# A change to a kernel

A Trainium2 kernel in raw Bass for eight cores. Each change is traced through the code before it is run; then its result is given, and at the end why.

## The inputs

From the reference program:

~~~python
kernel_name = 'mk_prb_d1_jaxref_1024_48b3e3'
def setup_inputs(seed: int = 0):
    np.random.seed(seed)
    _w = jnp.asarray
    def _L0_attn_setup():
        import jax, jax.numpy as jnp
        import numpy as np
        B, L, D, N = (2, 2048, 1024, 16)
        H = D // N
        THETA = 10000.0
        def apply_rope(x):
            l, h = (x.shape[-2], x.shape[-1])
            freqs = THETA ** (-jnp.arange(0, h, 2, dtype=jnp.float32) / h)
            ang = jnp.arange(l, dtype=jnp.float32)[:, None] * freqs
            cos, sin = (jnp.cos(ang), jnp.sin(ang))
            x_even = x[..., 0::2]
            x_odd = x[..., 1::2]
            out_even = cos * x_even - sin * x_odd
            out_odd = sin * x_even + cos * x_odd
            return jnp.stack((out_even, out_odd), axis=-1).reshape(x.shape)
        key = jax.random.key(seed)
        ks = jax.random.split(key, 9)
        s = 0.02
        return {'x': jax.random.normal(ks[0], (B, L, D), dtype=jnp.float32), 'Wq': jax.random.normal(ks[1], (D, D), dtype=jnp.float32) * s, 'bq': jax.random.normal(ks[2], (D,), dtype=jnp.float32) * s, 'Wk': jax.random.normal(ks[3], (D, D), dtype=jnp.float32) * s, 'bk': jax.random.normal(ks[4], (D,), dtype=jnp.float32) * s, 'Wv': jax.random.normal(ks[5], (D, D), dtype=jnp.float32) * s, 'bv': jax.random.normal(ks[6], (D,), dtype=jnp.float32) * s, 'Wo': jax.random.normal(ks[7], (D, D), dtype=jnp.float32) * s, 'bo': jax.random.normal(ks[8], (D,), dtype=jnp.float32) * s, 'scale': jnp.ones((1,), dtype=jnp.float32) * H ** (-0.5)}
    _L0_attn_in = _L0_attn_setup()
    def _L0_ffn_setup():
        import jax, jax.numpy as jnp
        import numpy as np
        THRESHOLD = 0.1
        key = jax.random.key(seed)
        k1, k2, k3 = jax.random.split(key, 3)
        B, S, D, E = (4, 4096, 1024, 8)
        inputs = jax.random.normal(k1, (B, S, D), dtype=jnp.float32)
        gate_w = jax.random.normal(k2, (D, E), dtype=jnp.float32) * 0.02
        gate_b = jnp.zeros((E,), dtype=jnp.float32)
        expert_w = jax.random.normal(k3, (E, D, D), dtype=jnp.float32) * 0.02
        expert_b = jnp.zeros((E, D), dtype=jnp.float32)
        return {'inputs': inputs, 'gate_w': gate_w, 'gate_b': gate_b, 'expert_w': expert_w, 'expert_b': expert_b}
    _L0_ffn_in = _L0_ffn_setup()
    _d = {
        "L0_attn_x": _L0_attn_in["x"],
        "L0_attn_Wq": _L0_attn_in["Wq"],
        "L0_attn_bq": _L0_attn_in["bq"],
        "L0_attn_Wk": _L0_attn_in["Wk"],
        "L0_attn_bk": _L0_attn_in["bk"],
        "L0_attn_Wv": _L0_attn_in["Wv"],
        "L0_attn_bv": _L0_attn_in["bv"],
        "L0_attn_Wo": _L0_attn_in["Wo"],
        "L0_attn_bo": _L0_attn_in["bo"],
        "L0_attn_scale": _L0_attn_in["scale"],
        "L0_ffn_gate_w": _L0_ffn_in["gate_w"],
        "L0_ffn_gate_b": _L0_ffn_in["gate_b"],
        "L0_ffn_expert_w": _L0_ffn_in["expert_w"],
        "L0_ffn_expert_b": _L0_ffn_in["expert_b"],
    }
    _x0 = _d["L0_attn_x"]
    _d["L0_attn_x"] = jax.random.normal(jax.random.fold_in(jax.random.key(seed), 1), (16, 2048, 1024), dtype=_x0.dtype)
    del _x0
    return _d
~~~

## The kernel

This version passes the check below. Parts that the changes do not touch are left out, as marked.

~~~python
import numpy as np
from contextlib import ExitStack
import concourse.bass as bass
import concourse.mybir as mybir
from concourse.bass_utils import run_bass_kernel_spmd
F32 = mybir.dt.float32
BF16 = mybir.dt.bfloat16
AF = mybir.ActivationFunctionType
ALU = mybir.AluOpType
AX = mybir.AxisListType
BC = 2
L = 2048
DM = 1024
NH = 16
HD = 64
NP = 8
NWIN = 4
NT = 16
NFC = 8
NQ = 4
NSLOT = 160
FILL = (10, 14)
LAG_V = 4
LAG_T = 2
LAG_W = 6
WIN0 = (0, 2, 6, 12)
def moment_slot(m):
    return {150: 0, 152: 1, 154: 2}.get(m)
def slot_list():
    return [(dc, win, ds) for dc in range(NP) for win in range(NWIN) for ds in range(2 * win + 2)]
def tail_steps(s):
    out = []
    lag = LAG_W if s == 0 else NT
    for k in range(NT + lag):
        if k < NT:
            out.append(("moe", 1, 7, k))
        if s == 0 and 0 <= k - LAG_T < NT:
            out.append(("ln", 0, 0, k - LAG_T))
        if k == lag - 1 and s == 0:
            out.append(("bv", 1, 0, 0))
        if 0 <= k - lag < NT:
            out.append(("wo", 1, 8, k - lag))
    if s == 0:
        for tt in range(NT):
            out.append(("v0", 0, 0, tt))
        out.append(("bv", 0, 0, 0))
    for tt in range(NT):
        out.append(("wo", 0, 8, tt))
    return out
def group_numbers():
    num = {}
    for s in range(BC):
        for icol in range(2):
            for e in range(8):
                if (icol, e) != (1, 7):
                    for tt in range(NT):
                        num[(s, icol, e, tt)] = len(num)
        for kind, icol, e, tt in tail_steps(s):
            if kind in ("moe", "wo"):
                num[(s, icol, e, tt)] = len(num)
    return num
def build_program():
    nc = bass.Bass("TRN2", target_bir_lowering=False, detect_race_conditions=False,
                   dynamic_dma_scratch_size=8192)
    def din(name, shape):
        return nc.dram_tensor(name, list(shape), F32, kind="ExternalInput").ap()
    x_d = din("x", (BC, L, DM))
    wqk_d = din("wqk", (4, 128, 4096))
    wv_d = din("wv", (2, 128, NFC * 512))
    wex_d = din("wex", (9, 2, 128, NFC * 512))
    gw_d = din("gw", (128, 64))
    bqk_d = din("bqk", (128, 16))
    bvz_d = din("bvz", (128, NFC * 9))
    ebx_d = din("ebx", (128, DM))
    gb_d = din("gb", (128, 128))
    ct_d = din("ct", (128, L))
    st_d = din("stb", (128, L))
    tri_d = din("tri", (128, 256))
# ... lines 79 to 82 left out
    out_d = nc.dram_tensor("out", [BC, L, DM], F32, kind="ExternalOutput").ap()
    part_d = nc.dram_tensor("part", [BC, L, 512], F32, kind="Internal").ap()
    rec_d = nc.dram_tensor("rec", [BC * NP, 2 * L], BF16, kind="Internal").ap()
    es = ExitStack()
    def sb(name, shape, dt):
        return es.enter_context(nc.sbuf_tensor("s_" + name, list(shape), dt))
    def sem(name):
        return es.enter_context(nc.semaphore(name))
    xnT = sb("xnT", (128, NFC * L), BF16)
    qo = sb("qo", (128, NP * L), BF16)
    kT = sb("kT", (128, NP * L), BF16)
    kTf = kT[:, :].bitcast(F32)
    qof = qo[:, :].bitcast(F32)
    vh = sb("vh", (128, NT * DM), BF16)
    R1 = sb("R1", (128, 8192), F32)
# ... lines 98 to 101 left out
    W = [sb("w0", (128, 4096), BF16), sb("w1", (128, 4096), BF16)]
    Z = sb("Z", (128, 8192), BF16)
    SM = Z[:, 6144:8192].bitcast(F32)
    XS = sb("XS", (128, 2048), F32)
    sqb = XS[:, :].bitcast(BF16)
    rb = sqb[:, 2048:4096]
    XT = sb("XT", (128, 2048), BF16)
# ... lines 109 to 115 left out
    e32 = sb("e32", (128, 32), BF16)
    bvz = sb("bvz", (128, NFC * 9), BF16)
    ones = sb("ones", (32, 128), BF16)
    one32 = sb("one32", (128, 32), BF16)
# ... lines 120 to 139 left out
    wcol = sb("wcol", (128, 128), F32)
    wbf = sb("wbf", (128, 128), BF16)
    RS = sb("RS", (128, 128), F32)
    RT = sb("RT", (128, 32), F32)
    RR = sb("RR", (128, 32), BF16)
    P = [es.enter_context(nc.psum_tensor("P%d" % i, [128, 512], F32)) for i in range(8)]
    OP, SP = P[6], P[7]
    AI = AF.Identity
    GN = group_numbers()
    SLOTS = slot_list()
    def pt(m, kp, h):
        o = ((m % 3) * 4 + kp * 2 + h) * 512
        return Z[:, o:o + 512]
    def x_tile(s, tt):
        if s == 0:
            src = kTf if tt < 8 else qof
            return src[:, (tt % 8) * 1024:(tt % 8 + 1) * 1024]
        if tt in (0, 9):
            return XS[:, 0:1024]
        return kTf[:, ((tt - 1) % 9) * 1024:((tt - 1) % 9 + 1) * 1024]
    def done_in(m):
        first = sum(FILL) * (m // 2) + (FILL[0] if m % 2 else 0)
        return range(first // 8, (first + FILL[m % 2]) // 8)
    s_id = sem("id")
    s_gw = sem("gw_")
    s_cb = sem("cb")
    s_cf = sem("cf")
    s_ms = sem("ms")
    s_wv = [sem("wv0"), sem("wv1")]
    s_w = [sem("wl0"), sem("wl1")]
    s_cs = sem("cs")
    s_x = [sem("x%d" % i) for i in range(NT)]
    s_bn = sem("bn")
    s_ag = sem("ag")
    s_ep = sem("ep")
    s_va = sem("va")
    s_rs = sem("rs")
    s_nm = sem("nm")
    s_xn = sem("xn")
    s_tp = sem("tp")
    s_xt = sem("xt")
    s_vp = sem("vp")
    s_ve = sem("ve")
    s_gl = sem("gl")
# ... lines 184 to 201 left out
    s_dg = sem("dg_")
    s_nb = sem("nb")
    s_ng = sem("ng")
    s_g = sem("g_")
    s_gx = sem("gx")
    s_wb = sem("wb")
    s_wt = sem("wt")
    s_wa = sem("wa")
    s_sc = sem("sc")
    s_ex = sem("ex")
    s_mk = sem("mk")
    s_av = sem("av")
    s_ob = sem("ob")
    s_sm = sem("sm")
    s_sd = [sem("sd0"), sem("sd1")]
    s_ra = sem("ra")
    s_rr = sem("rr")
    s_rd = sem("rd")
    s_rb = sem("rb_")
    s_on = sem("on")
    s_mo = sem("mo")
    s_ac = sem("ac")
    s_ax = [sem("ax%d" % i) for i in range(4)]
    s_ps = [sem("ps0"), sem("ps1")]
    s_pl = [sem("pl%d" % i) for i in range(4)]
    s_bz = sem("bz")
    s_eb = sem("eb")
    s_o1 = sem("o1")
    s_o0 = sem("o0")
    def half_no(s, t, qd, half):
        return ((s * 2 + t) * NQ + qd) * 2 + half
    def item_no(s, t, qd, win):
        return ((s * 2 + t) * NQ + qd) * NWIN + win
    def load_no(s, kind, icol, e):
        if kind == "qk":
            return s * 22 + e
        return s * 22 + (4 + icol * 8 + e if e < 8 else 21 - icol)
    def sent_to(w):
        n = w // 4
        return (n * 6 + (2, 0, 6, 0)[w % 4]) if w % 2 == 0 else n * 8 + (0, 4, 0, 8)[w % 4]
    def sum_rows(win):
        return ((0, 0), (0, 1)) if win == 0 else ((0, 0), (0, 1), (1, 0), (1, 1))
    def win_no(s, dc, win):
        return (s * NP + dc) * NWIN + win
    def tensor_program(t):
        def transposes(s, tt):
            n = s * NT + tt
            t.wait_ge(s_xn, n + 1)
            if n >= 2:
                t.wait_ge(s_xt, n - 1)
            bank = P[2 + tt % 2][:, :].bitcast(BF16)
            for fc in range(NFC):
                mm = t.transpose(bank[:, fc * 128:(fc + 1) * 128],
                                 XT[:, (tt % 2) * 1024 + fc * 128:(tt % 2) * 1024 + (fc + 1) * 128],
                                 idb[:, :])
            mm.then_inc(s_tp, 1)
        def v_group(s, half, tt):
            g = s * 32 + half * NT + tt
# ... lines 260 to 265 left out
            bank = P[4 + tt % 2]
            for fc in range(NFC):
                mm = t.matmul(bank[:, 0:512], xnT[:, fc * L + tt * 128: fc * L + (tt + 1) * 128],
                              Z[:, half * 4096 + fc * 512: half * 4096 + fc * 512 + 512],
                              start=(fc == 0), stop=(fc == NFC - 1))
            mm.then_inc(s_vp, 1)
        def gate(s, tt):
            if s > 0 and tt == 0:
                t.wait_ge(s_ob, win_no(s, 0, 0))
                t.wait_ge(s_sm, win_no(s, 0, 0))
            for fc in range(NFC):
                mm = t.matmul(P[7][:, tt * 8:(tt + 1) * 8],
                              xnT[:, fc * L + tt * 128: fc * L + (tt + 1) * 128],
                              gws[:, fc * 8:(fc + 1) * 8], start=(fc == 0), stop=(fc == NFC - 1))
            if tt == NT - 1:
                mm.then_inc(s_gl, 1)
        def stats(h):
            t.wait_ge(s_sq, h + 1)
            if h > 0:
                t.wait_ge(s_sr, h)
            o = (h % 2) * 2048
            for eo in range(2):
                for w2 in range(2):
                    mm = t.matmul(P[6][32 * w2:32 * w2 + 32, 0:512], e32[:, :],
                                  sqb[:, o + eo * 1024 + w2 * 512: o + eo * 1024 + w2 * 512 + 512],
                                  start=(eo == 0), stop=(eo == 1))
            mm.then_inc(s_sp, 1)
        def wait_weights(ld):
            t.wait_ge(s_w[ld % 2], 16 * (ld // 2 + 1))
        def group(s, icol, e, tt):
            g = GN[(s, icol, e, tt)]
            bank = P[g % 2]
            if tt == 0:
                wait_weights(load_no(s, "ex", icol, e))
            if g >= 2:
                t.wait_ge(s_ac, g - 1)
            wsl = W[load_no(s, "ex", icol, e) % 2]
            src = xnT if e < 8 else qo
            if e == 8:
                t.wait_ge(s_wa, 2 * (s + 1))
                t.wait_ge(s_eb, 2 - icol)
                t.matmul(bank[:, 0:512], aug[:, tt * 128:(tt + 1) * 128],
                         ebx[:, icol * 512:(icol + 1) * 512], start=True, stop=False)
                if icol == 1 and tt == 0:
                    t.wait_ge(s_on, NP * (s + 1))
            for fc in range(NFC):
                mm = t.matmul(bank[:, 0:512], src[:, fc * L + tt * 128: fc * L + (tt + 1) * 128],
                              wsl[:, fc * 512:(fc + 1) * 512],
                              start=(fc == 0 and e < 8), stop=(fc == NFC - 1))
                if fc == NFC - 1:
                    mm.then_inc(s_mo, 1)
                yield
        def experts(s):
            for icol in range(2):
                for e in range(8):
                    if (icol, e) != (1, 7):
                        for tt in range(NT):
                            yield from group(s, icol, e, tt)
        def scores(s, m):
            dc, win, ds = SLOTS[m]
            mg = s * NSLOT + m
            for kp in range(2):
                kc = ds * 2 + kp
                off = max(0, (kc - 4 * win) * 128)
                if mg > 0:
                    t.wait_ge(s_ex, 2 * (mg - 1) + kp + 1)
                for h in range(2):
                    mm = t.matmul(P[2 + kp * 2 + h][:, off:512],
                                  kT[h * 64:h * 64 + 64, dc * L + kc * 128: dc * L + (kc + 1) * 128],
                                  qo[h * 64:h * 64 + 64, dc * L + win * 512 + off: dc * L + (win + 1) * 512],
                                  start=True, stop=True)
                mm.then_inc(s_sc, 1)
        def values(s, m):
            dc, win, ds = SLOTS[m]
            mg = s * NSLOT + m
            if ds == 0 and win_no(s, dc, win) > 0:
                t.wait_ge(s_ob, win_no(s, dc, win))
                t.wait_ge(s_sm, win_no(s, dc, win))
            for kp in range(2):
                kc = ds * 2 + kp
                off = max(0, (kc - 4 * win) * 128)
                t.wait_ge(s_ex, 2 * mg + kp + 1)
                if kc >= 4 * win:
                    t.wait_ge(s_mk, win_no(s, dc, win) * 4 + kc - 4 * win + 1)
                vb = kc * DM + dc * 128
                for q in range(4):
                    t.matmul(OP[q * 32:q * 32 + 32, off:512], vh[:, vb + q * 32:vb + q * 32 + 32],
                             pt(m, kp, q // 2)[:, off:512], start=kc == 0, stop=kc == 4 * win + 3)
            for kp in range(2):
                kc = ds * 2 + kp
                off = max(0, (kc - 4 * win) * 128)
                for h in range(2):
                    r = h * 32 if win == 0 else kp * 64 + h * 32
                    mm = t.matmul(SP[r:r + 32, off:512], one32[:, :], pt(m, kp, h)[:, off:512],
                                  start=ds == 0 and (kp == 0 or win > 0),
                                  stop=ds == 2 * win + 1 and (kp == 1 or win > 0))
            last = ds == 2 * win + 1
            if last:
                mm.then_inc(s_av, 1)
        t.wait_ge(s_id, 16)
        for s in range(BC):
# ... lines 367 to 378 left out
            for tq in range(2):
                for qd in range(NQ):
                    ld = load_no(s, "qk", 0, tq * 2 + qd // 2)
                    if qd % 2 == 0:
                        wait_weights(ld)
                    for win in range(NWIN):
                        it = item_no(s, tq, qd, win)
                        b = (it % 2) * 2
                        if it >= 2:
                            t.wait_ge(s_t4, it - 1)
                        if s > 0 and tq == 0 and qd == 0:
                            t.wait_ge(s_ac, GN[(s - 1, 0, 8, NT - 1)] + 1)
                        for eo in range(2):
                            wo = ((qd % 2) * 2 + eo) * 1024
                            for fc in range(NFC):
                                mm = t.matmul(P[b + eo][:, 0:512],
                                              W[ld % 2][:, wo + fc * 128: wo + (fc + 1) * 128],
                                              xnT[:, fc * L + win * 512: fc * L + (win + 1) * 512],
                                              start=(fc == 0), stop=(fc == NFC - 1))
                            mm.then_inc(s_po if eo else s_pe, 1)
                        if win % 2 == 1:
                            h = half_no(s, tq, qd, win // 2)
                            if h > s * 16:
                                stats(h - 1)
            for tt in range(NT):
                v_group(s, 1, tt)
                if tt == 3:
                    stats(s * 16 + 15)
                if tt == 10:
                    t.wait_ge(s_dg, s + 1)
                    t.matmul(P[6][:, 0:16], ones[:, :], dg[:, :],
                             start=True, stop=True).then_inc(s_nb, 1)
                if tt == 13 or tt == 15:
                    r = (tt - 13) // 2
                    t.wait_ge(s_wb, s + 1)
                    t.wait_ge(s_ng, s + 1)
                    if r == 1:
                        t.wait_ge(s_wa, 2 * s + 1)
                    for k in range(8):
                        mm = t.transpose(P[6][:, :].bitcast(BF16)[0:8, k * 128:(k + 1) * 128],
                                         wbf[:, (r * 8 + k) * 8:(r * 8 + k) * 8 + 8], idb[:, :])
                    mm.then_inc(s_wt, 1)
            t.wait_ge(s_mv[0], 16 * 8 * 8 * (s + 1))
            t.wait_ge(s_mv[1], 16 * 8 * 8 * (s + 1))
            t.wait_ge(s_ng, s + 1)
            t.wait_ge(s_ve, 32 * (s + 1))
            t.wait_ge(s_t4, 32 * (s + 1))
            t.wait_ge(s_wa, 2 * (s + 1))
            fill = experts(s)
            for m in range(NSLOT):
                scores(s, m)
                if m % 2 == 0 and m > 0:
                    values(s, m - 2)
                    values(s, m - 1)
                for _ in range(FILL[m % 2]):
                    next(fill)
            values(s, NSLOT - 2)
            values(s, NSLOT - 1)
            for kind, icol, e, tt in tail_steps(s):
                if kind in ("moe", "wo"):
                    for _ in group(s, icol, e, tt):
                        pass
                elif kind == "ln":
                    if tt == 0:
                        t.wait_ge(s_ex, 2 * NSLOT * (s + 1))
                    transposes(s + 1, tt)
                elif kind == "v0":
                    t.wait_ge(s_xt, (s + 1) * NT + tt + 1)
                    v_group(s + 1, 0, tt)
                    gate(s + 1, tt)
                else:
                    wait_weights(load_no(s, "ex", icol, 8))
                    if icol == 1:
                        t.wait_ge(s_ob, win_no(s + 1, 0, 0))
                        t.wait_ge(s_sm, win_no(s + 1, 0, 0))
                    else:
                        t.wait_ge(s_eb, 1)
                    for fc in range(NFC):
                        mm = t.matmul(P[6][0:9, 0:512], bvz[:, fc * 9:(fc + 1) * 9],
                                      W[load_no(s, "ex", icol, 8) % 2][:, fc * 512:(fc + 1) * 512],
                                      start=(fc == 0), stop=(fc == NFC - 1))
                    mm.then_inc(s_bz, 1)
    def vector_program(v):
        def moments(s, tt):
            n = s * NT + tt
            xs = x_tile(s, tt)
            b = tt % 2
            v.wait_ge(s_x[tt], 16 * (s + 1))
            if s > 0 and tt == 0:
                v.wait_ge(s_nm, NT * s)
                v.wait_ge(s_rs, NT * s)
                v.wait_ge(s_xn, NT * s)
            v.bn_stats(st12[:, b * 12:b * 12 + 6], xs[:, 0:512])
            v.bn_stats(st12[:, b * 12 + 6:b * 12 + 12], xs[:, 512:1024]).then_inc(s_bn, 1)
            v.wait_ge(s_bn, n + 1)
            v.bn_aggr(mvar[:, tt * 2:tt * 2 + 2], st12[:, b * 12:b * 12 + 12]).then_inc(s_ag, 1)
            v.wait_ge(s_ag, n + 1)
            v.tensor_scalar(lr1[:, tt:tt + 1], mvar[:, tt * 2 + 1:tt * 2 + 2], 1e-5, None,
                            op0=ALU.add).then_inc(s_ep, 1)
            v.wait_ge(s_ep, n + 1)
            v.reciprocal(lr2[:, tt:tt + 1], lr1[:, tt:tt + 1]).then_inc(s_va, 1)
        def shift(s, tt):
            v.wait_ge(s_rs, s * NT + tt + 1)
            v.tensor_scalar(nmr[:, tt:tt + 1], mvar[:, tt * 2:tt * 2 + 1], rstd[:, tt:tt + 1], -1.0,
                            op0=ALU.mult, op1=ALU.mult).then_inc(s_nm, 1)
        def v_out(s, half, tt):
            v.wait_ge(s_vp, s * 32 + half * NT + tt + 1)
            o = tt * DM + half * 512
            v.tensor_copy(vh[:, o:o + 512], P[4 + tt % 2][:, 0:512]).then_inc(s_ve, 1)
        def stat_max(h):
            tq = h // 8 % 2
            col = tq * 8 + h % 8
            v.wait_ge(s_sp, h + 1)
            if h >= 16:
                v.wait_ge(s_m2, h // 16)
            v.reduce_max(stat[:, col:col + 1], P[6][0:64, 0:512], axis=AX.X).then_inc(s_sr, 1)
        def evict(s, icol, e, tt):
            g = GN[(s, icol, e, tt)]
            a = R1[:, tt * 512:(tt + 1) * 512]
            bank = P[g % 2]
            v.wait_ge(s_mo, g + 1)
            if e == 0:
                if tt % 4 == 0:
                    v.wait_ge(s_ax[tt // 4], 64 * (2 * s + icol + 1))
            elif e < 8 or icol == 1:
                v.wait_ge(s_ac, GN[(s, icol, e - 1, tt)] + 1)
            else:
                a = kTf[:, tt * 512:(tt + 1) * 512]
                if tt % 4 == 0:
                    v.wait_ge(s_pl[tt // 4], 64 * (s + 1))
            if e < 8:
                v.scalar_tensor_tensor(a, bank[:, 0:512], wcol[:, tt * 8 + e: tt * 8 + e + 1], a,
                                       op0=ALU.mult, op1=ALU.add).then_inc(s_ac, 1)
            else:
                v.tensor_tensor(a, a, bank[:, 0:512], op=ALU.add).then_inc(s_ac, 1)
        def sums(s, dc, win):
            w = win_no(s, dc, win)
            o = (w % 2) * 512
            v.wait_ge(s_av, w + 1)
            if w >= 2:
                v.wait_ge(s_sd[w % 2], 16 * sent_to(w - 2))
            n = 64 if win == 0 else 128
            v.tensor_copy(SM[0:n, o:o + 512], SP[0:n, 0:512]).then_inc(s_sm, 1)
        def recip(s, dc):
            w = win_no(s, dc, 3)
            p = s * NP + dc
            v.wait_ge(s_sd[0], 16 * sent_to(w - 1))
            v.wait_ge(s_sd[1], 16 * sent_to(w))
            c = (p % 2) * 64
            v.tensor_tensor(RT[:, :], RS[:, c:c + 32], RS[:, c + 32:c + 64], op=ALU.add).then_inc(s_ra, 1)
            v.wait_ge(s_ra, p + 1)
            if p > 0:
                v.wait_ge(s_rd, 16 * p)
            with nc.allow_low_precision(reason="reciprocal in f32 internally, one rounding"):
                v.reciprocal(RR[:, :], RT[:, :]).then_inc(s_rr, 1)
        def scale_out(s, dc):
            p = s * NP + dc
            v.wait_ge(s_rb, 32 * (p + 1))
            v.wait_ge(s_ob, win_no(s, dc, 3) + 1)
            o = qo[:, dc * L:(dc + 1) * L]
            v.tensor_tensor(o, o, rb, op=ALU.mult).then_inc(s_on, 1)
        def mask(s, m, kp):
            dc, win, ds = SLOTS[m]
            kc = ds * 2 + kp
            if kc >= 4 * win:
                off = (kc - 4 * win) * 128
                v.wait_ge(s_ex, 2 * (s * NSLOT + m) + kp + 1)
                o = ((m % 3) * 4 + kp * 2) * 512
                blk = Z[:, o:o + 1024].rearrange("p (h c) -> p h c", h=2)[:, :, off:off + 128]
                v.tensor_tensor(blk, blk, tri[:, :].rearrange("p (h c) -> p h c", h=2),
                                op=ALU.mult).then_inc(s_mk, 1)
# ... lines 550 to 553 left out
        for s in range(BC):
# ... lines 555 to 567 left out
            for tq in range(2):
# ... lines 569 to 573 left out
                for qd in range(NQ):
                    bE = bqk[:, tq * 8 + qd * 2: tq * 8 + qd * 2 + 1]
                    bO = bqk[:, tq * 8 + qd * 2 + 1: tq * 8 + qd * 2 + 2]
                    for win in range(NWIN):
                        it = item_no(s, tq, qd, win)
                        E, O = P[(it % 2) * 2], P[(it % 2) * 2 + 1]
# ... lines 580 to 601 left out
            v.wait_ge(s_m1, s + 1)
            v.tensor_tensor(sthi[:, :], sthi[:, :], stat[0:32, :], op=ALU.max).then_inc(s_m2, 1)
            v.wait_ge(s_m2, s + 1)
            v.reduce_max(stm[:, :], sthi[:, :].rearrange("p (c h) -> p c h", h=2),
# ... lines 606 to 617 left out
            for qd in range(NQ):
                v.wait_ge(s_rt, s + 1)
                mm = v.tensor_scalar(dg[:, qd * 4:(qd + 1) * 4], eye[:, :], stp[:, qd:qd + 1], None,
                                     op0=ALU.mult)
            mm.then_inc(s_dg, 1)
            v.wait_ge(s_gx, s + 1)
            e3 = ge.rearrange("p (t e) -> p t e", e=8)
# ... lines 625 to 631 left out
            v.wait_ge(s_g, gs + 6)
            v.scalar_tensor_tensor(gw1, ge, 0.1, ge, op0=ALU.is_ge, op1=ALU.mult).then_inc(s_g, 1)
            v.wait_ge(s_g, gs + 7)
            v.reduce_sum(g16[:, :], w3, axis=AX.X).then_inc(s_g, 1)
            v.wait_ge(s_g, gs + 8)
            v.reciprocal(g16r[:, :], g16[:, :]).then_inc(s_wb, 1)
            v.wait_ge(s_wb, 3 * s + 1)
            v.tensor_tensor(wcol[:, :].rearrange("p (t e) -> p t e", e=8), w3,
                            g16r[:, :].unsqueeze(2).to_broadcast([128, 16, 8]),
                            op=ALU.mult).then_inc(s_wb, 1)
            v.wait_ge(s_wb, 3 * s + 2)
            v.tensor_copy(wbf[:, :], wcol[:, :]).then_inc(s_wb, 1)
            v.wait_ge(s_nb, s + 1)
            v.tensor_scalar(negm[:, :], P[6][:, 0:16], -1.0, None, op0=ALU.mult).then_inc(s_ng, 1)
            for r in range(2):
                v.wait_ge(s_wt, 2 * s + r + 1)
                v.tensor_copy(aug[0:8, r * 1024:(r + 1) * 1024],
                              P[6][:, :].bitcast(BF16)[0:8, 0:1024]).then_inc(s_wa, 1)
            order = [(icol, e, tt) for icol in range(2) for e in range(8) for tt in range(NT)]
            for m in range(NSLOT):
                dc, win, ds = SLOTS[m]
                if ds == 0 and m > 0:
                    pd, pw, _ = SLOTS[m - 1]
                    sums(s, pd, pw)
                mask(s, m, 0)
                ready = [order[g] for g in done_in(m)]
                evict(s, *ready[0])
                mask(s, m, 1)
                for g in ready[1:]:
                    evict(s, *g)
                if dc > 0:
                    if WIN0[win] + ds == 6:
                        recip(s, dc - 1)
                    if WIN0[win] + ds == 12:
                        scale_out(s, dc - 1)
                if s == 0 and moment_slot(m) is not None:
                    moments(1, moment_slot(m))
            sums(s, NP - 1, NWIN - 1)
            for kind, icol, e, tt in tail_steps(s):
                if kind == "moe":
                    evict(s, icol, e, tt)
                    if tt == (2 if s == 0 else 4):
                        recip(s, NP - 1)
                    if tt == (4 if s == 0 else 10):
                        scale_out(s, NP - 1)
                    if s == 0:
                        shift(1, tt)
                        if tt + 3 < NT:
                            moments(1, tt + 3)
                elif kind == "wo":
                    evict(s, icol, e, tt)
                elif kind == "bv":
                    v.wait_ge(s_bz, 2 - icol)
                    eb = ebx[0:9, icol * 512:(icol + 1) * 512]
                    v.tensor_tensor(eb, eb, P[6][0:9, 0:512], op=ALU.add).then_inc(s_eb, 1)
    def scalar_program(sc):
        def root(s, tt):
            sc.wait_ge(s_va, s * NT + tt + 1)
            sc.activation(rstd[:, tt:tt + 1], lr2[:, tt:tt + 1], AF.Sqrt).then_inc(s_rs, 1)
        def normalise(s, tt):
            n = s * NT + tt
            b = tt % 2
            sc.wait_ge(s_nm, n + 1)
            if n >= 2:
                sc.wait_ge(s_tp, n - 1)
            sc.activation(XT[:, b * 1024:(b + 1) * 1024], x_tile(s, tt), AI,
                          bias=nmr[:, tt:tt + 1], scale=rstd[:, tt:tt + 1]).then_inc(s_xn, 1)
        def spread(s, tt):
            n = s * NT + tt
            sc.wait_ge(s_tp, n + 1)
            if s > 0:
                sc.wait_ge(s_mo, GN[(s - 1, 1, 7, tt)] + 1)
            sc.activation(xnT[:, :].rearrange("p (f l) -> p f l", f=NFC)[:, :, tt * 128:(tt + 1) * 128],
                          P[2 + tt % 2][:, :].bitcast(BF16).rearrange("p (f l) -> p f l", f=NFC),
                          AI).then_inc(s_xt, 1)
        def v_out(s, half, tt):
            sc.wait_ge(s_vp, s * 32 + half * NT + tt + 1)
            o = tt * DM + half * 512
            sc.activation(vh[:, o:o + 512], P[4 + tt % 2][:, 0:512], AI).then_inc(s_ve, 1)
        def out_rows(s, dc, win):
            w = win_no(s, dc, win)
            sl = slice(dc * L + win * 512, dc * L + (win + 1) * 512)
            sc.wait_ge(s_av, w + 1)
            sc.activation(qo[:, sl], OP[:, 0:512], AI).then_inc(s_ob, 1)
        for s in range(BC):
            if s == 0:
# ... lines 718 to 725 left out
            for h in range(s * 16, s * 16 + 16):
# ... lines 727 to 730 left out
                if h % 16 == 0 and s > 0:
                    sc.wait_ge(s_on, NP * s)
                sc.activation(sqb[:, o:o + 1024], stg[:, o:o + 1024], AF.Square)
                sc.activation(sqb[:, o + 1024:o + 2048], stg[:, o + 1024:o + 2048],
# ... lines 735 to 744 left out
            for m in range(NSLOT):
                dc, win, ds = SLOTS[m]
                mg = s * NSLOT + m
                for kp in range(2):
                    off = max(0, (ds * 2 + kp - 4 * win) * 128)
                    sc.wait_ge(s_sc, 2 * mg + kp + 1)
                    for h in range(2):
                        c = dc * 2 + h
                        a = sc.activation(pt(m, kp, h)[:, off:512], P[2 + kp * 2 + h][:, off:512],
                                          AF.Exp, bias=negm[:, c:c + 1])
                    a.then_inc(s_ex, 1)
                if ds == 0 and m > 0:
                    pd, pw, _ = SLOTS[m - 1]
# ... lines 758 to 770 left out
    def pool_program(g):
        def load(ld, src):
            g.dma_start(out=W[ld % 2][:, :], in_=src).then_inc(s_w[ld % 2], 16)
        def load_expert(s, icol, e):
            load(load_no(s, "ex", icol, e), wex_d[e, icol])
        def load_v(half):
            g.dma_start(out=Z[:, half * 4096:(half + 1) * 4096], in_=wv_d[half]).then_inc(s_wv[half], 16)
        g.dma_start(out=idb[:, :], in_=idn_d).then_inc(s_id, 16)
        load_v(0)
        g.dma_start(out=gws[:, :], in_=gw_d).then_inc(s_gw, 16)
        load(0, wqk_d[0])
        for dst, src in ((tri, tri_d), (e32, e32_d), (bvz, bvz_d), (ebx, ebx_d)):
            g.dma_start(out=dst[:, :], in_=src).then_inc(s_cb, 16)
        load(1, wqk_d[1])
        load_v(1)
        for s in range(BC):
            for tq in range(2):
                for qd in range(NQ):
                    for win in range(NWIN):
                        it = item_no(s, tq, qd, win)
                        h = half_no(s, tq, qd, win // 2)
                        so = (h % 2) * 2048 + (win % 2) * 512
                        g.wait_ge(s_t2, it + 1)
                        if h >= 2 and win % 2 == 0:
                            g.wait_ge(s_mv[h % 2], 16 * 8 * (h // 2))
                            g.wait_ge(s_sq, h - 1)
                        g.tensor_tensor(stg[:, so:so + 512], tb[0], tb[1],
                                        op=ALU.subtract).then_inc(s_re, 1)
                        g.wait_ge(s_t4, it + 1)
                        g.tensor_tensor(stg[:, so + 1024:so + 1536], tb[2], tb[3],
                                        op=ALU.add).then_inc(s_ro, 1)
                    if qd % 2 == 1:
                        g.wait_ge(s_po, item_no(s, tq, qd, NWIN - 1) + 1)
                        if tq == 0:
                            load(load_no(s, "qk", 0, 2 + qd // 2), wqk_d[2 + qd // 2])
                        else:
                            load_expert(s, 0, qd // 2)
            for m in range(NSLOT):
                for k in done_in(m):
                    if k % NT == NT - 1:
                        p = k // NT
                        g.wait_ge(s_mo, GN[(s, p // 8, p % 8, NT - 1)] + 1)
                        if p + 2 < 16:
                            load_expert(s, (p + 2) // 8, (p + 2) % 8)
                        else:
                            load_expert(s, 1, 8)
            if s == 0:
                g.wait_ge(s_av, win_no(s, NP - 1, NWIN - 1) + 1)
                load_v(0)
                g.wait_ge(s_on, NP)
                load_v(1)
            g.wait_ge(s_mo, GN[(s, 1, 7, NT - 1)] + 1)
            load_expert(s, 0, 8)
            if s == 0:
                g.wait_ge(s_mo, GN[(s, 1, 8, NT - 1)] + 1)
                load(22, wqk_d[0])
                g.wait_ge(s_mo, GN[(s, 0, 8, NT - 1)] + 1)
                load(23, wqk_d[1])
    def sync_program(y):
        def x_load(s, tt):
            y.dma_start(out=x_tile(s, tt),
                        in_=x_d[s, tt * 128:(tt + 1) * 128, :]).then_inc(s_x[tt], 16)
        def tables():
            y.dma_start(out=Ct, in_=ct_d).then_inc(s_cs, 16)
            y.dma_start(out=St, in_=st_d).then_inc(s_cs, 16)
        def acc_load(s, icol, tt):
            y.dma_start(out=R1[:, tt * 512:(tt + 1) * 512],
                        in_=x_d[s, tt * 128:(tt + 1) * 128,
                                icol * 512:(icol + 1) * 512]).then_inc(s_ax[tt // 4], 16)
        def send_sums(s, dc, win):
            w = win_no(s, dc, win)
            p = s * NP + dc
            o = (w % 2) * 512
            y.wait_ge(s_sm, w + 1)
            if w >= 8 and win == 0:
                y.wait_ge(s_rr, p - 1)
            for kp, h in sum_rows(win):
                c = (p % 2) * 64 + kp * 32 + h * 16 + win * 4
                r = kp * 64 + h * 32
                y.dma_start(out=RS[:, c:c + 4],
                            in_=SM[r:r + 1, o:o + 512].rearrange("o (p j) -> o p j", j=4)
                            ).then_inc(s_sd[w % 2], 16)
        def send_recip(s, dc):
            p = s * NP + dc
            y.wait_ge(s_rr, p + 1)
            y.dma_start(out=rec_d[p].rearrange("(c p j) -> p c j", c=8, j=4),
                        in_=RR[:, :].rearrange("p (c j) -> p c j", j=4)).then_inc(s_rd, 16)
        def spread_recip(s, dc):
            p = s * NP + dc
            y.wait_ge(s_rd, 16 * (p + 1))
            if p > 0:
                y.wait_ge(s_on, p)
            for h in range(2):
                y.dma_start(out=rb[h * 64:h * 64 + 64, :],
                            in_=rec_d[p:p + 1, h * L:(h + 1) * L].to_broadcast([64, L])
                            ).then_inc(s_rb, 16)
        for tt in range(NT):
# ... lines 868 to 873 left out
        for s in range(BC):
            for tq in range(2):
                dst = qo if tq else kT
                for qd in range(NQ):
                    for half in range(2):
# ... lines 879 to 898 left out
            for m in range(NSLOT):
# ... lines 900 to 903 left out
                if dc > 0:
                    if WIN0[win] + ds == 0 and s == 0:
                        y.wait_ge(s_sc, 2 * m)
                        x_load(1, dc)
                    if WIN0[win] + ds == 7:
# ... lines 909 to 911 left out
                if m >= 2:
                    for k in done_in(m - 2):
# ... lines 914 to 918 left out
                        if (icol, e) == (0, 7):
                            y.wait_ge(s_ac, GN[(s, 0, 7, tt)] + 1)
                            y.dma_start(out=part_d[s, tt * 128:(tt + 1) * 128, :],
                                        in_=R1[:, tt * 512:(tt + 1) * 512]).then_inc(s_ps[tt % 2], 16)
            y.wait_ge(s_sc, 2 * NSLOT * (s + 1))
            if s == 0:
                x_load(1, 8)
# ... lines 926 to 928 left out
            def part_load(tt):
                y.dma_start(out=kTf[:, tt * 512:(tt + 1) * 512],
                            in_=part_d[s, tt * 128:(tt + 1) * 128, :]).then_inc(s_pl[tt // 4], 16)
            if s == 0:
                for tt in range(9, NT):
                    y.wait_ge(s_xn, NT + 1 if tt == 9 else NT + tt - 8)
                    x_load(1, tt)
                y.wait_ge(s_xn, 2 * NT)
            for tt in range(NT):
                part_load(tt)
            for kind, icol, e, tt in tail_steps(s):
# ... lines 940 to 942 left out
                elif kind == "wo":
                    y.wait_ge(s_ac, GN[(s, icol, 8, tt)] + 1)
                    src = R1 if icol else kTf
                    y.dma_start(out=out_d[s, tt * 128:(tt + 1) * 128, icol * 512:(icol + 1) * 512],
                                in_=src[:, tt * 512:(tt + 1) * 512]).then_inc(s_o1 if icol else s_o0, 16)
            y.wait_ge(s_o0, 16 * NT * (s + 1))
        y.wait_ge(s_o1, 16 * NT * BC)
# ... lines 950 to 957 left out
def _host_inputs(L0_attn_Wq, L0_attn_bq, L0_attn_Wk, L0_attn_bk, L0_attn_Wv,
# ... lines 959 to 968 left out
    def rows(qd, eo):
        return np.concatenate([(4 * qd + h) * HD + 2 * np.arange(32) + eo for h in range(4)])
# ... lines 971 to 997 left out
    ins["gb"] = np.tile(gb.reshape(1, 8), (128, 16))
# ... lines 999 to 1001 left out
    ins["ct"] = np.ascontiguousarray(np.tile(np.cos(ang).astype(f32).T, (4, 1)))
    ins["stb"] = np.ascontiguousarray(np.tile(np.sin(ang).astype(f32).T, (4, 1)))
# ... lines 1004 to 1028 left out
~~~

## The check

Each version is built for the chip and then run in the instruction-level simulator with its race detector on. The run must end, and the outputs must be finite and agree with the reference within bounds. A version can fail by a data race, a semaphore race, a deadlock, NaN or inf, wrong values, a read of memory that it has not written, or a refusal by the build. The simulator fills memory that was never written with NaN and refuses most reads of bytes that still belong to an earlier tile.

## Change 1, to the kernel above

~~~diff
--- before.py
+++ after.py
@@ -19,7 +19,7 @@
 NFC = 8
 NQ = 4
 NSLOT = 160
-FILL = (10, 14)
+NBETWEEN = 10
 LAG_V = 4
 LAG_T = 2
 LAG_W = 6
@@ -29,7 +29,7 @@
 def slot_list():
     return [(dc, win, ds) for dc in range(NP) for win in range(NWIN) for ds in range(2 * win + 2)]
 def tail_steps(s):
-    out = []
+    out = [("moe", p // 8, p % 8, tt) for p in range(NBETWEEN, 15) for tt in range(NT)]
     lag = LAG_W if s == 0 else NT
     for k in range(NT + lag):
         if k < NT:
@@ -50,11 +50,9 @@
 def group_numbers():
     num = {}
     for s in range(BC):
-        for icol in range(2):
-            for e in range(8):
-                if (icol, e) != (1, 7):
-                    for tt in range(NT):
-                        num[(s, icol, e, tt)] = len(num)
+        for p in range(NBETWEEN):
+            for tt in range(NT):
+                num[(s, p // 8, p % 8, tt)] = len(num)
         for kind, icol, e, tt in tail_steps(s):
             if kind in ("moe", "wo"):
                 num[(s, icol, e, tt)] = len(num)
@@ -158,8 +156,7 @@
             return XS[:, 0:1024]
         return kTf[:, ((tt - 1) % 9) * 1024:((tt - 1) % 9 + 1) * 1024]
     def done_in(m):
-        first = sum(FILL) * (m // 2) + (FILL[0] if m % 2 else 0)
-        return range(first // 8, (first + FILL[m % 2]) // 8)
+        return range(m - 1, m + 1) if m % 2 else range(0)
     s_id = sem("id")
     s_gw = sem("gw_")
     s_cb = sem("cb")
@@ -220,6 +217,7 @@
     s_rb = sem("rb_")
     s_on = sem("on")
     s_mo = sem("mo")
+    s_hf = sem("hf")
     s_ac = sem("ac")
     s_ax = [sem("ax%d" % i) for i in range(4)]
     s_ps = [sem("ps0"), sem("ps1")]
@@ -315,26 +313,47 @@
                 if fc == NFC - 1:
                     mm.then_inc(s_mo, 1)
                 yield
-        def experts(s):
-            for icol in range(2):
-                for e in range(8):
-                    if (icol, e) != (1, 7):
-                        for tt in range(NT):
-                            yield from group(s, icol, e, tt)
-        def scores(s, m):
+        def two_groups(s, j):
+            p, ta = 2 * j // NT, 2 * j % NT
+            icol, e = p // 8, p % 8
+            ld = load_no(s, "ex", icol, e)
+            g = GN[(s, icol, e, ta)]
+            if ta == 0:
+                wait_weights(ld)
+            if g >= 2:
+                t.wait_ge(s_ac, g)
+            def part(tt, fc, lo, start):
+                return t.matmul(P[tt % 2][:, 0:512],
+                                xnT[lo:lo + 64, fc * L + tt * 128: fc * L + (tt + 1) * 128],
+                                W[ld % 2][lo:lo + 64, fc * 512:(fc + 1) * 512],
+                                start=start and fc == 0, stop=not start and fc == NFC - 1)
+            for fc in range(NFC):
+                part(ta, fc, 0, True)
+                mb = part(ta + 1, fc, 64, True)
+                if fc == NFC - 1:
+                    mb.then_inc(s_hf, 1)
+                yield
+            t.wait_ge(s_hf, s * NSLOT // 2 + j + 1)
+            for fc in range(NFC):
+                ma = part(ta, fc, 64, False)
+                mb = part(ta + 1, fc, 0, False)
+                if fc == NFC - 1:
+                    ma.then_inc(s_mo, 1)
+                    mb.then_inc(s_mo, 1)
+                yield
+        def scores(s, m, kp):
             dc, win, ds = SLOTS[m]
             mg = s * NSLOT + m
-            for kp in range(2):
-                kc = ds * 2 + kp
-                off = max(0, (kc - 4 * win) * 128)
-                if mg > 0:
-                    t.wait_ge(s_ex, 2 * (mg - 1) + kp + 1)
-                for h in range(2):
-                    mm = t.matmul(P[2 + kp * 2 + h][:, off:512],
-                                  kT[h * 64:h * 64 + 64, dc * L + kc * 128: dc * L + (kc + 1) * 128],
-                                  qo[h * 64:h * 64 + 64, dc * L + win * 512 + off: dc * L + (win + 1) * 512],
-                                  start=True, stop=True)
-                mm.then_inc(s_sc, 1)
+            kc = ds * 2 + kp
+            off = max(0, (kc - 4 * win) * 128)
+            if mg > 0:
+                t.wait_ge(s_ex, 2 * (mg - 1) + kp + 1)
+            for h in range(2):
+                mm = t.matmul(P[2 + kp * 2 + h][:, off:512],
+                              kT[h * 64:h * 64 + 64, dc * L + kc * 128: dc * L + (kc + 1) * 128],
+                              qo[h * 64:h * 64 + 64, dc * L + win * 512 + off: dc * L + (win + 1) * 512],
+                              start=True, stop=True)
+            mm.then_inc(s_sc, 1)
         def values(s, m):
             dc, win, ds = SLOTS[m]
             mg = s * NSLOT + m
@@ -424,14 +443,22 @@
             t.wait_ge(s_ve, 32 * (s + 1))
             t.wait_ge(s_t4, 32 * (s + 1))
             t.wait_ge(s_wa, 2 * (s + 1))
-            fill = experts(s)
-            for m in range(NSLOT):
-                scores(s, m)
-                if m % 2 == 0 and m > 0:
+            scores(s, 0, 0)
+            for j in range(NSLOT // 2):
+                m = 2 * j
+                fill = two_groups(s, j)
+                if m > 0:
                     values(s, m - 2)
                     values(s, m - 1)
-                for _ in range(FILL[m % 2]):
+                scores(s, m, 1)
+                for _ in range(8):
                     next(fill)
+                scores(s, m + 1, 0)
+                scores(s, m + 1, 1)
+                for _ in range(8):
+                    next(fill)
+                if m + 2 < NSLOT:
+                    scores(s, m + 2, 0)
             values(s, NSLOT - 2)
             values(s, NSLOT - 1)
             for kind, icol, e, tt in tail_steps(s):
@@ -650,15 +677,14 @@
             order = [(icol, e, tt) for icol in range(2) for e in range(8) for tt in range(NT)]
             for m in range(NSLOT):
                 dc, win, ds = SLOTS[m]
+                if m > 0:
+                    for g in done_in(m - 1):
+                        evict(s, *order[g])
                 if ds == 0 and m > 0:
                     pd, pw, _ = SLOTS[m - 1]
                     sums(s, pd, pw)
                 mask(s, m, 0)
-                ready = [order[g] for g in done_in(m)]
-                evict(s, *ready[0])
                 mask(s, m, 1)
-                for g in ready[1:]:
-                    evict(s, *g)
                 if dc > 0:
                     if WIN0[win] + ds == 6:
                         recip(s, dc - 1)
@@ -666,14 +692,17 @@
                         scale_out(s, dc - 1)
                 if s == 0 and moment_slot(m) is not None:
                     moments(1, moment_slot(m))
+            for g in done_in(NSLOT - 1):
+                evict(s, *order[g])
             sums(s, NP - 1, NWIN - 1)
             for kind, icol, e, tt in tail_steps(s):
                 if kind == "moe":
                     evict(s, icol, e, tt)
-                    if tt == (2 if s == 0 else 4):
+                    if (icol, e, tt) == (NBETWEEN // 8, NBETWEEN % 8, 5):
                         recip(s, NP - 1)
-                    if tt == (4 if s == 0 else 10):
+                    if (icol, e, tt) == (NBETWEEN // 8, NBETWEEN % 8, 11):
                         scale_out(s, NP - 1)
+                if kind == "moe" and (icol, e) == (1, 7):
                     if s == 0:
                         shift(1, tt)
                         if tt + 3 < NT:
@@ -810,17 +839,18 @@
                     if k % NT == NT - 1:
                         p = k // NT
                         g.wait_ge(s_mo, GN[(s, p // 8, p % 8, NT - 1)] + 1)
-                        if p + 2 < 16:
-                            load_expert(s, (p + 2) // 8, (p + 2) % 8)
-                        else:
-                            load_expert(s, 1, 8)
-            if s == 0:
-                g.wait_ge(s_av, win_no(s, NP - 1, NWIN - 1) + 1)
-                load_v(0)
-                g.wait_ge(s_on, NP)
-                load_v(1)
-            g.wait_ge(s_mo, GN[(s, 1, 7, NT - 1)] + 1)
-            load_expert(s, 0, 8)
+                        load_expert(s, (p + 2) // 8, (p + 2) % 8)
+            for p in range(NBETWEEN, 16):
+                if p == 13 and s == 0:
+                    g.wait_ge(s_av, win_no(s, NP - 1, NWIN - 1) + 1)
+                    load_v(0)
+                    g.wait_ge(s_on, NP)
+                    load_v(1)
+                g.wait_ge(s_mo, GN[(s, p // 8, p % 8, NT - 1)] + 1)
+                if p + 2 < 16:
+                    load_expert(s, (p + 2) // 8, (p + 2) % 8)
+                else:
+                    load_expert(s, 15 - p, 8)
             if s == 0:
                 g.wait_ge(s_mo, GN[(s, 1, 8, NT - 1)] + 1)
                 load(22, wqk_d[0])
~~~

### Trace

1. The hunks, in order.
 - `FILL` gives way to `NBETWEEN = 10`.
 - `tail_steps` starts with passes p=10..14 as "moe"; `group_numbers` numbers p=0..9, then the tail.
 - `done_in(m)` is empty for even m and `{m-1, m}` for odd m.
 - New semaphore `s_hf`.
 - `two_groups` replaces `experts`: 64-row matmuls into P[0], P[1]. `scores` handles one kp.
 - The tensor slot loop is reordered over P[0..7].
 - Vector: evictions move to the head of the next slot; recip/scale_out of head pair 7 move to (1,2,5) and (1,2,11); shift/moments are limited to (1,7).
 - Pool: loads for p≥10 and `load_v` go to a new loop.

2. Group numbers. Batch 0 has 160 groups in slots, then 80 for p=10..14, 16 for p=15 and 32 "wo": 288 in all. Slot group number is 288s+16p+tt, so g%2 equals tt%2. `part` writes `P[tt % 2]` and `evict` reads `P[g % 2]`: the same bank. Pair j has p=2j//16: j=0 gives p0 tt0/1, j=40 gives p5 tt0/1, j=79 gives p9 tt14/15. `order[g]` for g=158,159 is (1,1,14/15), in agreement.

3. Arithmetic of a pair. Phase 1: bank ta takes rows 0–63 for fc 0..7, bank ta+1 takes rows 64–127. Phase 2 swaps them. Each bank gets all 8 fc on both halves. `start=start and fc == 0` is set on one matmul per bank. All 128 output partitions and 512 columns are written by it, so the bits are set throughout, and phase 2 adds. Between the phases come `scores(s, m + 1, 0/1)`, into P[2..5] only, so no other `start` clears P[0] or P[1]. Stationary and moving operands both start at `lo` 0 or 64, both are bf16, and the output is F32 of one bank. Legal.

4. Do two row tiles meet in one bank? The Trainium skill's PSUM page says that different row tiles may not write one bank at the same time and that software must order them. In phase 1 bank 0 sees only row tile 0 and bank 1 only row tile 64. At the swap stands `t.wait_ge(s_hf, s * NSLOT // 2 + j + 1)`, incremented by the last `mb` of phase 1. The last `ma` was issued before that `mb`, and the TensorE page states that matmuls start and complete in program order, so the wait covers both banks. Values: s=0 j=0 waits 1, j=79 waits 80, s=1 j=0 waits 81; one increment per pair. The next pair's phase 1 comes after `t.wait_ge(s_ac, g)`, which means groups 0..g-1 are evicted, both banks of the preceding pair included. For s=1, j=0 it is 288, every eviction of batch 0.

5. Can an eviction read early? `ma` adds 1 to `s_mo` for g, `mb` for g+1, in program order. Eviction of g starts at g+1 while `mb` may still write the other bank: different banks, no collision. Bank 0 got both halves by then.

6. Generator count. 8 `next` calls run phase 1, the eighth yielding after `s_hf` is attached; 8 more run the wait and phase 2, yielding after both `s_mo` increments. No StopIteration.

7. Scores order. Issue order is (0,0); then (0,1), (1,0), (1,1), (2,0); and so on, so `s_sc` reaches 2mg+kp+1 as the scalar engine waits. `scores(m,0)` waits for s_ex ≥ 2(m-1)+1 and `scores(m,1)` for 2m; those exps depend on scores already issued. Banks 2..5 each keep one row tile h.

8. Is a `pt` slot overwritten too soon? Exp of m writes slot m%3, last read by `values(m-3)`. For even m, `scores(m,0)` closes iteration m/2-1, in which `values(m-4)` and `values(m-3)` were issued earlier. For odd m, values through m-1 precede. In-order completion makes `s_sc` cover it. Slot 3: `values(0)` is issued in iteration 1 ahead of `scores(3, ·)`.

9. Is there a cycle of tensor and vector? Vector slot m=2j evicts pair j-1, runs sums, then masks. Tensor iteration j needs the masks of m-2 and m-1 (vector slots before m), then `s_ac` for pair j-1 (first act of slot m). If a window starts at m, sums waits for `s_av` from `values(m-1)`, issued before the pair's wait. In iteration j+1 `values(m)` needs that sums, whose inputs are already issued. Middle, m=80: evict 78, 79, whose matmuls ended iteration 39; sums needs `values(79)`, in iteration 40 ahead of the `s_ac` wait. Last: `values(158)`, `values(159)` need the masks of 158 and 159; pair 79 is evicted after slot 159, then the final sums. The first tail group 160 waits for s_ac ≥ 159. No cycle.

10. Expert weights. Pass p uses W[p%2], since load number is 22s+4+p. Pool loads p+2 after the last `s_mo` of p: slots cover p=0..9, the new loop p=10..15. p=13 loads pass 15 (number 19); p=14 loads `load_expert(s, 1, 8)`, number 20; p=15 loads (0,8), number 21. Parities match the buffers released.

11. `load_v` at p==13. Half 0 waits for the last `s_av`; half 1, over `SM` and the third pt slot, waits for `s_on` ≥ 8. `scale_out` of pair 7 runs at tail group (1,2,11), which needs only weights already loaded. It also needs sync's reciprocal DMAs: in the passing code they had to be issued before sync blocks on `s_xn`, because scale_out at tt 4 preceded the shifts of later tiles; their lines are left out, but they cannot hang on the later tail loop for s=0. No circle with Pool.

12. Next batch's xnT. `spread` waits for GN[(0,1,7,tt)]+1; passes 10..14 precede pass 15 in the tail, so their reads of xnT are over. kT is reused by `x_load(1, dc)` after s_sc ≥ 2m = 40·dc, all scores of dc-1; that count still holds.

13. Sync's part stores. Groups 112..127 appear in `done_in(m - 2)` at m=115..129, two each odd m, after `s_ac` of vector slot m-1. Group 128 is evicted at slot 130 and needs the R1 reload of tt 0..3; group 140 at slot 142 needs tt 12..15. Lines 914–918 are left out; the printed pace is slower than before, and all of 112..157 is visited.

14. Other users of `tail_steps`: vector guards (1,7), tensor handles "moe" generically. Scalar's tail and sync's lines 940–942 are left out, so whether they count "moe" steps cannot be settled.

15. Weighing. No printed line yields a fault. The riskiest new access is phase 2 writing a bank from the other row tile, closed by `t.wait_ge(s_hf, s * NSLOT // 2 + j + 1)`. The remaining doubt is the unseen tail lines. The forecast is a pass.

Verdict before the run: it passes the check (chance of passing: 80 in 100).

### Result

The version passed the check. It also gave the right result on a Trainium2 chip.

## Why change 1 passed

A near version failed with a data race:

~~~text
PsumBankConflict: PSUM bank conflict (core 0): PE WRITE(P0) and the earlier PE WRITE(P0) both use PSUM bank 0, partitions 0-31, and nothing orders them: the earlier instruction is PE instruction #1126 and engine PE is only synchronized with PE instructions through #1109. PSUM collision: two Tensor Engine matmuls from different row tiles (stationary operands at SBUF partitions 0 and 64, tiling mode 64x128) write the same PSUM bank quadrant (partitions 0-127 and 0-127) without ordering. The PE array runs different row tiles of one tiling mode concurrently; on trn2 this is NRT error 1004 (PSUM_COLLISION) at 4 or more fp32 columns per matmul and silently wrong sums at 1-2 columns.
[cut]
~~~

From that version to this one:

~~~diff
--- before.py
+++ after.py
@@ -218,4 +218,5 @@
     s_on = sem("on")
     s_mo = sem("mo")
+    s_hf = sem("hf")
     s_ac = sem("ac")
     s_ax = [sem("ax%d" % i) for i in range(4)]
@@ -329,6 +330,9 @@
             for fc in range(NFC):
                 part(ta, fc, 0, True)
-                part(ta + 1, fc, 64, True)
+                mb = part(ta + 1, fc, 64, True)
+                if fc == NFC - 1:
+                    mb.then_inc(s_hf, 1)
                 yield
+            t.wait_ge(s_hf, s * NSLOT // 2 + j + 1)
             for fc in range(NFC):
                 ma = part(ta, fc, 64, False)
@@ -448,16 +452,12 @@
                     values(s, m - 1)
                 scores(s, m, 1)
-                for _ in range(6):
+                for _ in range(8):
                     next(fill)
                 scores(s, m + 1, 0)
-                for _ in range(2):
-                    next(fill)
                 scores(s, m + 1, 1)
-                for _ in range(6):
+                for _ in range(8):
                     next(fill)
                 if m + 2 < NSLOT:
                     scores(s, m + 2, 0)
-                for _ in range(2):
-                    next(fill)
             values(s, NSLOT - 2)
             values(s, NSLOT - 1)
~~~

The delicate place is the swap inside `two_groups`. Phase 1 writes bank ta from rows 0–63 and bank ta+1 from rows 64–127; phase 2 writes each bank from the other row tile. The Trainium skill's PSUM page says that different row tiles may not access one bank at the same time and that software must order them.

The order comes from `mb.then_inc(s_hf, 1)` on the last phase 1 matmul and `t.wait_ge(s_hf, s * NSLOT // 2 + j + 1)` before phase 2. The last phase 1 write into bank ta, `part(ta, fc, 0, True)`, is issued before that `mb`, and the TensorE page states that matmuls complete in program order, so the one increment covers both banks. Toward the next pair, `t.wait_ge(s_ac, g)` waits until both banks are evicted.

The near version lacked that increment and wait. Its message names two PE writes to P0 from row tiles at partitions 0 and 64, with PE synchronized only through #1109 while the earlier write is #1126. Only `part` writes P0 in 64-row tiles, and the wait on `s_ac` orders one pair after another, so these are a phase 1 matmul and a phase 2 matmul of one pair. The regrouped `next(fill)` calls also differ, but they only move the `scores` matmuls, which write P[2] to P[5] and add no wait on phase 1. The passing run includes the simulator and a chip.

The trace in hindsight. The forecast was right. Step 4 decided it: the wait on `s_hf` lies between the two row tiles of each bank, and its count, 1 to 80 and then 81 onward, agrees with one increment per pair.

Step 8 is false in "For odd m, values through m-1 precede": when `scores(m, ·)` is issued for odd m, only values through m-2 have been issued, and `values(m-1)` follows in the next iteration. Its conclusion holds, since the slot's last reader is `values(m-3)`. Step 4 misnames one write: in phase 1 the matmul into bank ta is the unnamed `part(ta, fc, 0, True)`, and `ma` exists only in phase 2. The order that it claims is right.

Steps 11, 13 and 14 rested partly on left-out lines of `sync_program` and `scalar_program`; step 11 inferred the order of sync's reciprocal DMAs. The pass settles those doubts for this run.

To carry over. When a change splits a contraction into row tiles of one tiling mode that swap PSUM banks, check that a completion wait or an explicit drain stands between the last write of one row tile and the first write of the other into each bank.
